# A change to a kernel

A Trainium2 kernel in raw Bass. Each change is traced through the code before it is run; then its result is given, and at the end why.

## The inputs

From the reference program:

~~~python
kernel_name = 'mk_gnn_preln_d4_gnn_r32_9e9c52'
~~~

The reference program's inputs, by name, type and shape:

~~~text
x: float32 [3125, 32]
src: int32 [103125]
dst: int32 [103125]
edge_attr_2: float32 [103125, 2]
edge_attr_3: float32 [103125, 3]
L0_gnn_w: float32 [4, 32, 32]
L0_gnn_fc_w: float32 [1, 64]
L0_gnn_fc_b: float32 [1]
L0_gnn_bias: float32 [32]
L1_gnn_W1_l: float32 [32, 64]
L1_gnn_b1: float32 [64]
L1_gnn_W1_r: float32 [32, 64]
L1_gnn_W2_l: float32 [64, 32]
L1_gnn_b2: float32 [32]
L1_gnn_W2_r: float32 [64, 32]
L2_gnn_g: float32 [32, 96]
L2_gnn_mu: float32 [3, 2]
L2_gnn_sigma: float32 [3, 2]
L2_gnn_root: float32 [32, 32]
L2_gnn_bias: float32 [32]
L3_gnn_stn1_w: float32 [125, 1, 64]
L3_gnn_stn1_b: float32 [64]
L3_gnn_stn2_w: float32 [125, 64, 64]
L3_gnn_stn2_b: float32 [64]
L3_gnn_stn3_w: float32 [64, 64]
L3_gnn_stn3_b: float32 [64]
L3_gnn_stn4_w: float32 [64, 3]
L3_gnn_stn4_b: float32 [3]
L3_gnn_conv_w: float32 [125, 32, 32]
L3_gnn_conv_b: float32 [32]
~~~

## The kernel

This version passes the check below. Parts that the changes do not touch are left out, as marked.

~~~python
from contextlib import ExitStack
import concourse.bass as bass
from concourse import mybir
F32 = mybir.dt.float32
I32 = mybir.dt.int32
BF16 = mybir.dt.bfloat16
ALU = mybir.AluOpType
ACT = mybir.ActivationFunctionType
AX = mybir.AxisListType
P = 128
N = 3125
E = 103125
NB = -(-N // P)
NP = NB * P
NH = NB + 1
HB = 13
STEPS = E // (HB * P) + 1
# ... lines 18 to 21 left out
TB = 32
TB_D = 24
QUARTERS = 4
F = 32
FAR = F + 5 + 64
# ... lines 27 to 29 left out
        self.name, self.chunk, self.words, self.pairs = name, chunk, words, pairs
        self.blocks = 2 * pairs
# ... lines 32 to 42 left out
        self.eng, self.sem, self.n = eng, sem, 0
# ... lines 44 to 62 left out
def stage_setup(nc, g, ins):
    R, D = g.R, g.D
    with ExitStack() as c:
        sb = lambda name, shape, dt: c.enter_context(nc.sbuf_tensor(name, shape, dt))
        sem = lambda name: new_sem(nc, c, name)
# ... lines 68 to 81 left out
        copied = sem("su_copied")
# ... lines 83 to 139 left out
    shape = [P, to.shape[1], HB]
    return nc.vector.tensor_tensor(to[:], g.digits[:, 0:shape[1], :], digit.unsqueeze(1).to_broadcast(shape), ALU.is_equal)
def stage_histogram(nc, g):
    keys = ("src", "dst")
    with ExitStack() as c:
        sb = lambda name, shape, dt: c.enter_context(nc.sbuf_tensor(name, shape, dt))
        sem = lambda name: new_sem(nc, c, name)
# ... lines 147 to 150 left out
        count = [c.enter_context(nc.psum_tensor(f"hi_count_{k}", [P, NH], F32)) for k in keys]
        loaded, steps, split = sem("hi_loaded"), sem("hi_steps"), sem("hi_split")
        onehots, counted = sem("hi_onehots"), sem("hi_counted")
        with nc.Block() as block:
# ... lines 155 to 168 left out
            def _(dve):
# ... lines 170 to 178 left out
                def half(step, slot, k):
                    cols = bass.ds(step * HB, HB)
# ... lines 181 to 192 left out
            def _(pe):
                for cnt in count:
                    nc.tensor.matmul(cnt[:], g.zero_bf[:], g.zero_bf[:, 0:NH], start=True, stop=False)
                with pe.Fori(0, STEPS // 2) as i:
                    for slot in range(4):
                        pe.wait_ge(onehots, i * 4 + (slot + 1))
                        for j in range(HB):
                            last = nc.tensor.matmul(count[slot % 2][:], lo1[slot][:, :, j], hi1[slot][:, :, j],
# ... lines 201 to 207 left out
        sb = lambda name, shape, dt: c.enter_context(nc.sbuf_tensor(name, shape, dt))
        sem = lambda name: new_sem(nc, c, name)
# ... lines 210 to 272 left out
def stage_sort(nc, g, o, ones_weights=None):
    W = o.words
    A = W - 1
    with ExitStack() as c:
        sb = lambda name, shape, dt: c.enter_context(nc.sbuf_tensor(f"so_{o.name}_{name}", shape, dt))
        ps = lambda name, shape: c.enter_context(nc.psum_tensor(f"so_{o.name}_{name}", shape, F32))
        sem = lambda name: new_sem(nc, c, f"so_{o.name}_{name}")
        two = range(2)
        row = [sb(f"row{i}", [P, P * HB], I32) for i in two]
# ... lines 282 to 301 left out
        looks_read, placed, taken = sem("looks_read"), sem("placed"), sem("taken")
        low_in = [sem(f"low_in{i}") for i in two]
        apart_made, lows_made = sem("apart_made"), sem("lows_made")
        scattered = [rows_sem(nc, f"so_{o.name}_scattered{i}") for i in two]
        steps = sem("steps")
        half = STEPS // 2
        sl = None
        spans = [(1, half - 1, 0)]
        if ones_weights is not None:
            sl = Spline(nc, c, g, "p_1", 1, ones_weights.shape[2], g.sums_r64)
            both = sl.o.blocks - 2 - (half - 2)
            assert 0 < both < half - 2
            spans = [(1, 1 + both, 2), (1 + both, half - 1, 1)]
        def block_of(i, b, per, first):
            return i * 2 + b if per == 2 else i + (first + 1)
        with nc.Block() as block:
            @block.sync
            def _(sp):
                def load(step, b):
                    along = lambda of: of[bass.ds(step * (P * HB), P * HB)].rearrange("(a f) -> a f", a=1).to_broadcast([P, P * HB])
                    sp.dma_start(low[b][:], along(g.pad_lo[o.key])).then_inc(low_in[b], 16)
                    sp.dma_start(row[b][:], along(g.pad[o.key])).then_inc(row_in[b], 16)
# ... lines 324 to 337 left out
                for lo, hi, per in spans:
                    with sp.Fori(lo, hi) as i:
                        for b in two:
                            next_load(i * 2 + (b + 2), b)
                            if b < per:
                                sp.wait_ge(sl.spreads, block_of(i, b, per, both) + 1)
# ... lines 344 to 347 left out
            def _(dve):
                ch = Chain(dve, steps)
                def digits(step, b, turn, first):
                    cols = bass.ds(step * HB, HB)
                    dve.wait_ge(row_in[b], turn * 16 + 16)
                    one_hot(nc, g, lo1[b], g.lo[o.key][:, cols])
                    one_hot(nc, g, hi1[b], g.hi[o.key][:, cols]).then_inc(onehots, 1)
                    keys = row[b][:].rearrange("p (e j) -> p e j", j=HB)
                    for j in range(HB):
                        last = nc.vector.scalar_tensor_tensor(same[:, j, :], keys[:, :, j], g.key_f[o.key][:, bass.ds(step * HB + j, 1)],
                                                              g.before[:], ALU.is_equal, ALU.mult, accum_out=rank[b][:, j:j + 1])
                    last.then_inc(row_used, 1)
# ... lines 360 to 363 left out
                    flat = lambda t: t[:].rearrange("p k j -> p (k j)")
                    nc.vector.tensor_tensor_scan(flat(table[b]), flat(g.later), flat(counts), 0.0, ALU.mult, ALU.add).then_inc(tables, 1)
                    dve.wait_ge(tables, step + 1)
                def places(step, b, turn, first):
                    cols = bass.ds(step * HB, HB)
# ... lines 369 to 412 left out
            def _(pe):
                def histograms(step, b):
                    pe.wait_ge(onehots, step + 1)
                    for j in range(HB):
                        last = nc.tensor.matmul(ps_hist[b][:, j, :], lo1[b][:, :, j], hi1[b][:, :, j], start=True, stop=True)
                    last.then_inc(hist, 1)
                def lookups(step, b):
                    pe.wait_ge(tables, step + 1)
                    pe.wait_ge(lows_made, step + 1)
                    for j in range(HB):
                        last = nc.tensor.matmul(ps_look[b][:, j, :], lo_t[b][:, :, j], table[b][:, :, j], start=True, stop=True)
# ... lines 424 to 493 left out
        sb = lambda name, shape, dt=F32: c.enter_context(nc.sbuf_tensor(name, shape, dt))
        sem = lambda name: new_sem(nc, c, name)
# ... lines 496 to 501 left out
        loaded, steps, made, stored = sem("ck_loaded"), sem("ck_steps"), sem("ck_made"), sem("ck_stored")
# ... lines 503 to 526 left out
def stage_spread(nc, g, name, rows, table, width, marks, to):
    o = g.R
    per = o.chunks // P
    with ExitStack() as c:
        sb = lambda nm, shape: c.enter_context(nc.sbuf_tensor(f"{name}_{nm}", shape, F32))
        before, keep, marked, spread = sb("before", [P, width]), sb("keep", [P, per]), sb("marked", [P, per, width]), sb("spread", [P, per, width])
        scattered, got = rows_sem(nc, f"{name}_scattered"), rows_sem(nc, f"{name}_got")
        loaded, held, stored = (new_sem(nc, c, f"{name}_{n}") for n in ("loaded", "held", "stored"))
# ... lines 535 to 558 left out
def stage_collect(nc, g, name, o, sums, width, to):
    with ExitStack() as c:
        got = rows_sem(nc, f"{name}_got")
# ... lines 562 to 568 left out
def stage_collect_quarters(nc, g, name, sums, to):
    o = g.D
    last_row = (o.chunks // QUARTERS - 1) * QUARTERS
    with ExitStack() as c:
        ends = c.enter_context(nc.sbuf_tensor(f"{name}_ends", [P, QUARTERS - 1, F], F32))
        part = c.enter_context(nc.sbuf_tensor(f"{name}_part", [P, NB, F], F32))
        got = rows_sem(nc, f"{name}_got")
        loaded, steps = new_sem(nc, c, f"{name}_loaded"), new_sem(nc, c, f"{name}_steps")
        b3 = [P, NB, F]
        with nc.Block() as block:
# ... lines 579 to 588 left out
            def _(dve):
                ch = Chain(dve, steps)
                dve.wait_ge(loaded, 16)
                for q in range(QUARTERS - 1):
                    ch.step(nc.vector.tensor_mul(part[:], g.crossing[:, q, :].unsqueeze(2).to_broadcast(b3),
                                                 ends[:, q, :].unsqueeze(1).to_broadcast(b3)))
                    if q == 0:
                        dve.wait_ge(got, 16 * NB)
                    ch.step(nc.vector.tensor_add(to[:], to[:], part[:]))
def stage_gaussians(nc, g, mu_in, sigma_in, gauss):
    o = g.D
    per = o.tiles // QUARTERS
    with ExitStack() as c:
        sb = lambda nm, shape, dt=F32: c.enter_context(nc.sbuf_tensor(f"ga_{nm}", shape, dt))
        sem = lambda nm: new_sem(nc, c, f"ga_{nm}")
        rec = sb("rec", [P, o.tiles, o.words], I32)
        mu, scale, diff = sb("mu", [P, 3, 2]), sb("scale", [P, 3, 2]), sb("diff", [P, per, 3, 2])
        loaded, steps, dists, done = sem("loaded"), sem("steps"), sem("dists"), sem("done")
        b4 = [P, per, 3, 2]
        with nc.Block() as block:
            @block.sync
            def _(sp):
                sp.dma_start(rec[:].rearrange("p t w -> p (t w)"), o.rec.rearrange("(p t) w -> p (t w)", p=P)).then_inc(loaded, 16)
                for to, view in ((mu, mu_in), (scale, sigma_in)):
                    sp.dma_start(to[:].rearrange("p k d -> p (k d)"),
                                 view.rearrange("k d -> (k d)").unsqueeze(0).to_broadcast([P, 6])).then_inc(loaded, 16)
                sp.wait_ge(loaded, 48)
            @block.vector
            def _(dve):
# ... lines 618 to 622 left out
                for q in range(QUARTERS):
                    attr = rec[:, q * per:(q + 1) * per, 1:3].bitcast(F32)
# ... lines 625 to 627 left out
                    ch.step(nc.vector.tensor_reduce(gauss[:, :, q, :], diff[:], AX.X, ALU.add))
                dve.sem_inc(dists, 1)
            @block.scalar
            def _(act):
                act.wait_ge(dists, 1)
# ... lines 633 to 683 stand in the diff
    ch.step(nc.vector.tensor_scalar(t.mean[:], t.mean[:], 1.0 / F, None, ALU.mult))
    ch.step(nc.vector.tensor_sub(t.centred[:], g.x[:], b3(t.mean[:])))
    ch.step(nc.vector.tensor_mul(t.square[:], t.centred[:], t.centred[:]))
    ch.step(nc.vector.tensor_reduce(t.var[:], t.square[:], AX.X, ALU.add))
    ch.step(nc.vector.tensor_scalar(t.var[:], t.var[:], 1.0 / F, EPS_LN, ALU.mult, ALU.add))
# ... lines 689 to 695 left out
        sb = lambda nm, shape: c.enter_context(nc.sbuf_tensor(f"{name}_{nm}", shape, F32))
        self.mean, self.var = sb("mean", [P, NB]), sb("var", [P, NB])
# ... lines 698 to 700 left out
def stage_attention_inputs(nc, g, ins):
    with ExitStack() as c:
        sb = lambda name, shape, dt=F32: c.enter_context(nc.sbuf_tensor(name, shape, dt))
        sem = lambda name: new_sem(nc, c, name)
# ... lines 705 to 707 left out
        loaded, steps, zeroed = sem("a0_loaded"), sem("a0_steps"), sem("a0_zeroed")
        full = (NB - 1) * P
        with nc.Block() as block:
            @block.gpsimd
            def _(pool):
                nc.gpsimd.memset(g.x[:], 0.0).then_inc(zeroed, 1)
            @block.sync
            def _(sp):
                sp.dma_start(w[:], ins["L0_gnn_w"].rearrange("h f o -> f h o")).then_inc(loaded, 16)
                sp.dma_start(fc[:], ins["L0_gnn_fc_w"].to_broadcast([F, 2 * F])).then_inc(loaded, 16)
                sp.wait_ge(zeroed, 1)
                sp.dma_start(g.x[:, 0:NB - 1, :], ins["x"][0:full, :].rearrange("(b p) f -> p b f", p=P)).then_inc(loaded, 16)
                sp.dma_start(g.x[0:N - full, NB - 1, :], ins["x"][full:N, :]).then_inc(loaded, 16)
# ... lines 721 to 728 left out
def stage_attention_tables(nc, g, ins):
    with ExitStack() as c:
        sb = lambda name, shape, dt=F32: c.enter_context(nc.sbuf_tensor(name, shape, dt))
        sem = lambda name: new_sem(nc, c, name)
        row = sb("a1_row", [P, NB, FAR])
        near = g.near
        off = sb("a1_off", [P, NB])
        fc_b = sb("a1_fc_b", [P, 1])
        loaded, steps, made, stored = sem("a1_loaded"), sem("a1_steps"), sem("a1_made"), sem("a1_stored")
# ... lines 738 to 755 left out
def stage_attention(nc, g):
    o = g.R
    C8, S, V = o.per_tile, o.chunk, o.vb
    W, parts = 4 * (F + 1), V // P
    with ExitStack() as c:
        sb = lambda name, shape, dt=F32: c.enter_context(nc.sbuf_tensor(f"at_{name}", shape, dt))
        ps = lambda name, shape: c.enter_context(nc.psum_tensor(f"at_{name}", shape, F32))
        sem = lambda name: new_sem(nc, c, f"at_{name}")
# ... lines 764 to 766 left out
        near = [sb(f"near{b}", [P, C8]) for b in two]
# ... lines 768 to 777 left out
        factor, decay, run = ([sb(f"{n}{b}", [F + 1, 4, V]) for b in two] for n in ("factor", "decay", "run"))
        rows = [sb(f"rows{b}", [P, parts, W]) for b in two]
        ps_rows = ps("ps_rows", [P, parts, 256])
# ... lines 781 to 787 left out
        differences, exps, made, scanned, rows_turned, rows_copied, seen = (
            sem(n) for n in ("differences", "exps", "made", "scanned", "rows_turned", "rows_copied", "seen"))
        steps, taken, terms = sem("steps"), sem("taken"), sem("terms")
        turned, shifts, probs, turned_back, spreads, summed, copied = (
            sem(n) for n in ("turned", "shifts", "probs", "turned_back", "spreads", "summed", "copied"))
        rec_v = o.rec.rearrange("(p t) w -> p t w", p=P)
        near_v = g.near_chunk.rearrange("(t c) h -> h t c", c=C8)
        with nc.Block() as block:
            @block.sync
            def _(sp):
# ... lines 798 to 807 left out
                def factors(n, b, turn):
                    cols = bass.ds(n * V, V)
# ... lines 810 to 929 left out
            def _(act):
# ... lines 931 to 942 left out
                def pair(i, first):
                    for b in two:
# ... lines 945 to 960 left out
                        for k in two:
                            half = slice(k * (TB // 2), (k + 1) * (TB // 2))
                            last = nc.scalar.copy(sums[b][:, :, half, :].rearrange("f h t c -> f t h c"), ps_sum[k][:])
                        last.then_inc(copied, 1)
# ... lines 965 to 986 left out
class Spline:
    K = 125
    def __init__(self, nc, c, g, name, fin, fout, sums, stored=None, near=None):
        o = g.R
        self.nc, self.g, self.o, self.fin, self.fout, self.sums = nc, g, o, fin, fout, sums
        self.stored, self.near = stored, near
        self.C8, self.V = o.per_tile, o.vb
        self.parts = self.V // P
        self.XT = 4 if fin > 1 else TB
        self.XS = TB // self.XT
        self.HT = TB // 2
        self.bufs = 2 if near is not None else 1
        width = fin + 3 if near is not None else fin
        sb = lambda nm, shape, dt=F32: c.enter_context(nc.sbuf_tensor(f"{name}_{nm}", shape, dt))
        ps = lambda nm, shape: c.enter_context(nc.psum_tensor(f"{name}_{nm}", shape, F32))
        sem = lambda nm: new_sem(nc, c, f"{name}_{nm}")
        K, C8, V = self.K, self.C8, self.V
        self.w = sb("w", [K, fin, fout])
        self.rec = [sb(f"rec{b}", [P, TB, o.words], I32) for b in range(self.bufs)]
        self.far = [sb(f"far{b}", [P, TB, width]) for b in range(self.bufs)]
        self.shift = [sb(f"shift{b}", [C8, TB, 3]) for b in range(self.bufs)] if near is not None else []
        self.keep = sb("keep", [fout, V])
        self.pos = sb("pos", [P, TB, 3])
        self.up, self.down = sb("up", [P, TB * 3, 5]), sb("down", [P, TB * 3, 5])
        self.pair = sb("pair", [P, TB, 25])
        self.basis = [sb(f"basis{k}", [P, self.HT, K]) for k in range(2)]
        self.lows, self.highs, self.floor, self.roof = (sb(n, [P, 5]) for n in ("lows", "highs", "floor", "roof"))
        self.spread_to = [sb(f"spread{k}", [P, self.XT, fin, C8]) for k in range(2)]
        self.outer = sb("outer", [K, fin, V])
        self.run, self.carry = sb("run", [fout, V]), sb("carry", [fout, 1])
        self.rows = sb("rows", [P, self.parts, fout])
        if fin > 1:
            self.ps_outer = [ps(f"ps_outer{k}", [K, fin, C8]) for k in range(3)]
        else:
            self.ps_outer = [ps("ps_outer", [K, fin, V])]
        self.ps_out = ps("ps_out", [fout, V])
        self.ps_rows = ps("ps_rows", [P, self.parts, fout])
        if near is not None:
            self.ps_shift = ps("ps_shift", [P, TB, 3])
            self.gathered = [rows_sem(nc, f"{name}_gathered{b}") for b in range(2)]
        self.loaded = [sem(f"loaded{b}") for b in range(self.bufs)]
        self.loads = 16 * (1 + (stored is not None) + (near is not None))
        self.const, self.keep_in, self.out = sem("const"), sem("keep_in"), sem("out")
        self.shifts, self.positions, self.bases, self.spreads = sem("shifts"), sem("positions"), sem("bases"), sem("spreads")
        self.products, self.outers, self.made, self.scanned = sem("products"), sem("outers"), sem("made"), sem("scanned")
        self.turned, self.copied, self.seen = sem("turned"), sem("copied"), sem("seen")
        self.rec_v = o.rec.rearrange("(p t) w -> p t w", p=P)
        self.keep_v = o.keep.rearrange("(a v) -> a v", a=1)
    def begin_sync(self, sp, weights):
        sp.dma_start(self.w[:], weights).then_inc(self.const, 16)
    def load(self, sp, m, b):
        sp.dma_start(self.rec[b][:], self.rec_v[:, bass.ds(m * TB, TB), :]).then_inc(self.loaded[b], 16)
        if self.stored is not None:
            sp.dma_start(self.far[b][:], self.stored[:, bass.ds(m * TB, TB), :]).then_inc(self.loaded[b], 16)
        if self.near is not None:
            sp.dma_start(self.shift[b][:], self.near[bass.ds(m * self.V, self.V), :].rearrange("(t c) d -> c t d", c=self.C8)).then_inc(self.loaded[b], 16)
    def begin_vector(self, dve, ch):
# ... lines 1044 to 1051 left out
        dve.sem_inc(self.scanned, 1)
        dve.sem_inc(self.positions, 1)
        dve.sem_inc(self.spreads, 1)
    def points(self, dve, ch, m, b, turn, first=False):
# ... lines 1056 to 1058 left out
        if self.near is not None:
# ... lines 1060 to 1062 left out
            nc.vector.tensor_sub(self.pos[:], self.pos[:], self.ps_shift[:]).then_inc(self.positions, 1)
# ... lines 1064 to 1069 left out
        wide = lambda ap: ap.unsqueeze(1).to_broadcast(b5)
# ... lines 1071 to 1080 left out
        for k in range(2):
            if k == 1 or not first:
                dve.wait_ge(self.products, m * TB + (1 - (1 - k) * self.HT))
# ... lines 1084 to 1089 left out
    def spread(self, dve, m, b, steps):
        nc = self.nc
        bx = [P, self.XT, self.fin, self.C8]
        for s in steps:
            if s >= 2:
                dve.wait_ge(self.products, m * TB + ((s - 1) * self.XT + 1))
            nc.vector.tensor_mul(self.spread_to[s % 2][:], self.far[b][:, s * self.XT:(s + 1) * self.XT, 0:self.fin].unsqueeze(3).to_broadcast(bx),
                                 self.o.mask[:].unsqueeze(1).unsqueeze(1).to_broadcast(bx)).then_inc(self.spreads, 1)
    def scan(self, dve, ch, m):
# ... lines 1099 to 1101 left out
        dve.wait_ge(self.turned, m + 1)
        nc.vector.tensor_tensor_scan(self.run[:], self.keep[:], self.ps_out[:], self.carry[:], ALU.mult, ALU.add).then_inc(self.scanned, 1)
        dve.wait_ge(self.scanned, m + 2)
        ch.step(nc.vector.tensor_copy(self.carry[:], self.run[:, self.V - 1:self.V]))
    def begin_tensor(self, pe):
        pe.wait_ge(self.const, 16)
        pe.sem_inc(self.products, 1)
        pe.sem_inc(self.made, 1)
        pe.sem_inc(self.turned, 1)
# ... lines 1111 to 1115 left out
    def outer_products(self, pe, m):
        ring = len(self.ps_outer)
        for t in range(TB):
# ... lines 1119 to 1122 left out
            if self.fin == 1:
                if t == 0:
                    pe.wait_ge(self.outers, m + 1)
                to = self.ps_outer[0][:, 0, t * self.C8:(t + 1) * self.C8]
            else:
                if t >= ring:
                    pe.wait_ge(self.outers, m * TB + (t - ring + 2))
                to = self.ps_outer[t % ring][:].rearrange("k f c -> k (f c)")
            self.nc.tensor.matmul(to, self.basis[t // self.HT][:, t % self.HT, :],
                                  self.spread_to[(t // self.XT) % 2][:, t % self.XT, :, :].rearrange("p f c -> p (f c)"),
                                  start=True, stop=True).then_inc(self.products, 1)
    def through_weights(self, pe, m):
        pe.wait_ge(self.outers, m + 2 if self.fin == 1 else m * TB + (TB + 1))
        pe.wait_ge(self.scanned, m + 1)
        for f in range(self.fin):
            last = self.nc.tensor.matmul(self.ps_out[:], self.w[:, f, :], self.outer[:, f, :], start=(f == 0), stop=(f == self.fin - 1))
        last.then_inc(self.made, 1)
    def turn(self, pe, m):
        pe.wait_ge(self.scanned, m + 2)
        pe.wait_ge(self.copied, m + 1)
        pe.sem_inc(self.seen, 1)
        for q in range(self.parts):
            last = self.nc.tensor.transpose(self.ps_rows[:, q, :], self.run[:, q * P:(q + 1) * P], self.g.ident[0:self.fout, 0:self.fout])
        last.then_inc(self.turned, 1)
    def load_marks(self, act, m):
        act.dma_start(self.keep[:], self.keep_v[:, bass.ds(m * self.V, self.V)].to_broadcast([self.fout, self.V])).then_inc(self.keep_in, 16)
    def begin_scalar(self, act):
        self.load_marks(act, 0)
        act.sem_inc(self.outers, 1)
        act.sem_inc(self.copied, 1)
        act.sem_inc(self.out, 16)
    def copy_products(self, act, m):
        act.wait_ge(self.made, m + 1)
        if self.fin == 1:
            act.wait_ge(self.products, m * TB + (TB + 1))
            self.nc.scalar.copy(self.outer[:], self.ps_outer[0][:]).then_inc(self.outers, 1)
            return
        for t in range(TB):
            act.wait_ge(self.products, m * TB + (t + 2))
            self.nc.scalar.copy(self.outer[:, :, t * self.C8:(t + 1) * self.C8], self.ps_outer[t % len(self.ps_outer)][:]).then_inc(self.outers, 1)
    def store_rows(self, act, m):
        act.wait_ge(self.turned, m + 2)
        act.wait_ge(self.out, m * 16 + 16)
        self.nc.scalar.copy(self.rows[:], self.ps_rows[:]).then_inc(self.copied, 1)
        act.wait_ge(self.copied, m + 2)
        act.dma_start(self.sums[bass.ds(m * self.V, self.V), :].rearrange("(q p) w -> p q w", p=P), self.rows[:]).then_inc(self.out, 16)
        self.load_marks(act, m + 1)
    def end_scalar(self, act):
        act.wait_ge(self.out, 16 * self.o.blocks + 16)
        act.wait_ge(self.keep_in, 16 * self.o.blocks + 16)
def stage_spline_gathered(nc, g, name, weights, fin, fout, sums, table, near):
    with ExitStack() as c:
        sl = Spline(nc, c, g, name, fin, fout, sums, near=near)
        steps, taken = new_sem(nc, c, f"{name}_steps"), new_sem(nc, c, f"{name}_taken")
        o, two = g.R, range(2)
        with nc.Block() as block:
            @block.sync
            def _(sp):
                sl.begin_sync(sp, weights)
                for b in two:
                    sl.load(sp, b, b)
                with sp.Fori(1, o.pairs) as i:
# ... lines 1185 to 1188 left out
            def _(pool):
                with pool.Fori(0, o.pairs) as i:
                    for b in two:
                        pool.wait_ge(sl.loaded[b], i * sl.loads + sl.loads)
                        pool.sem_inc(taken, 1)
                        for t in range(TB):
                            pool.indirect_dma_start(out=sl.far[b][:, t, :], out_offset=None, in_=table[:, :],
                                                    in_offset=bass.IndirectOffsetOnAxis(ap=sl.rec[b][:, t, 0:1], axis=0)).then_inc(sl.gathered[b], 16)
# ... lines 1197 to 1241 left out
def stage_aggregate(nc, g, name, table, sums, gauss=None, sl=None, sl_from=0, sl_ahead=False, sl_weights=None):
    o = g.D
    Q = QUARTERS
    GT = TB_D // Q
# ... lines 1246 to 1248 left out
    V = GT * o.per_tile
    parts = V // P
    width = 3 * F if gauss is not None else F
    per = o.tiles // Q
    with ExitStack() as c:
        sb = lambda nm, shape, dt=F32: c.enter_context(nc.sbuf_tensor(f"{name}_{nm}", shape, dt))
        ps = lambda nm, shape: c.enter_context(nc.psum_tensor(f"{name}_{nm}", shape, F32))
        sem = lambda nm: new_sem(nc, c, f"{name}_{nm}")
# ... lines 1257 to 1259 left out
        got = [sb(f"got{b}", [P, GT, Q, width]) for b in two]
        mixed = [sb(f"mixed{b}", [P, GT, Q, F]) for b in two] if gauss is not None else got
        run = [sb(f"run{b}", [Q * F, V]) for b in two]
        rows = [sb(f"rows{b}", [P, parts, Q * F]) for b in two]
        ps_sum = [ps(f"ps_sum{b}", [Q * F, V]) for b in two]
        ps_rows = ps("ps_rows", [P, parts, Q * F])
        loaded, out = ([sem(f"{n}{b}") for b in two] for n in ("loaded", "out"))
        gathered = [rows_sem(nc, f"{name}_gathered{b}") for b in two]
        steps, taken, seen = sem("steps"), sem("taken"), sem("seen")
        mixes, summed, scanned, turned, copied = (sem(n) for n in ("mixes", "summed", "scanned", "turned", "copied"))
        rec_v = o.rec.rearrange("(p q t) w -> p q t w", p=P, q=Q)
        loads = 16 * (1 + Q)
        with nc.Block() as block:
            @block.sync
            def _(sp):
                def load(n, b):
                    sp.dma_start(rec[b][:].rearrange("p q t w -> p q (t w)"),
                                 rec_v[:, :, bass.ds(n * GT, GT), :].rearrange("p q t w -> p q (t w)")).then_inc(loaded[b], 16)
                    for q in range(Q):
                        marks = o.keep[bass.ds(n * V + q * (o.chunks // Q), V)]
# ... lines 1280 to 1306 left out
            def _(pool):
                with pool.Fori(0, o.pairs) as i:
                    for b in two:
                        pool.wait_ge(loaded[b], i * loads + loads)
                        pool.sem_inc(taken, 1)
                        for t in range(GT):
                            for q in range(Q):
                                pool.indirect_dma_start(out=got[b][:, t, q, :], out_offset=None, in_=table[:, :],
                                                        in_offset=bass.IndirectOffsetOnAxis(ap=rec[b][:, q, t, 0:1], axis=0)).then_inc(gathered[b], 16)
            @block.tensor
            def _(pe):
                def products(i, b):
                    if gauss is not None:
                        pe.wait_ge(mixes, i * 2 + (b + 1))
                    else:
                        pe.wait_ge(gathered[b], i * (16 * TB_D) + 16 * TB_D)
                    pe.wait_ge(scanned, i * 2 + 1)
                    for t in range(GT):
                        last = nc.tensor.matmul(ps_sum[b][:, t * o.per_tile:(t + 1) * o.per_tile],
                                                mixed[b][:, t, :, :].rearrange("p q f -> p (q f)"), o.mask[:], start=True, stop=True)
                    last.then_inc(summed, 1)
                def transposes(i, b):
                    pe.wait_ge(scanned, i * 2 + (b + 2))
                    pe.wait_ge(copied, i * 2 + (b + 1))
                    pe.sem_inc(seen, 1)
                    for k in range(parts):
                        last = nc.tensor.transpose(ps_rows[:, k, :], run[b][:, k * P:(k + 1) * P], g.ident[:])
                    last.then_inc(turned, 1)
# ... lines 1335 to 1359 left out
            def _(dve):
                ch = Chain(dve, steps)
                def sums_of(i, b):
                    if gauss is not None:
# ... lines 1364 to 1367 left out
                        to = mixed[b][:].rearrange("p t q f -> p (t q) f")
# ... lines 1369 to 1444 left out
def stage_nodes(nc, g, name, biases, work, stores=()):
    with ExitStack() as c:
        sb = lambda nm, shape: c.enter_context(nc.sbuf_tensor(f"{name}_{nm}", shape, F32))
        sem = lambda nm: new_sem(nc, c, f"{name}_{nm}")
        rows = [sb(f"bias{k}", [P, view.shape[0]]) for k, view in enumerate(biases)]
        t = NormBuffers(nc, c, name)
        loaded, steps, finished, stored, act_in, act_out = (
            sem(n) for n in ("loaded", "steps", "finished", "stored", "act_in", "act_out"))
        calls = []
        with nc.Block() as block:
            @block.sync
            def _(sp):
                for to, view in zip(rows, biases):
                    sp.dma_start(to[:], view.unsqueeze(0).to_broadcast([P, view.shape[0]])).then_inc(loaded, 16)
# ... lines 1459 to 1464 left out
            def _(dve):
# ... lines 1466 to 1468 left out
                def act_in_place(ap, func):
                    calls.append((ap, func))
                    dve.sem_inc(act_in, 1)
                    dve.wait_ge(act_out, len(calls))
                work(ch, rows, act_in_place, t)
                dve.sem_inc(finished, 1)
# ... lines 1475 to 1479 left out
def layers(nc, g, ins, out):
# ... lines 1481 to 1493 left out
    c, sb = scope()
    with c:
        g.near = sb("l0_near", [P, NB, 4])
        g.spline_h, tmp = sb("l3_h1", [P, NB, 64]), sb("l3_tmp1", [P, NB, 64])
        stage_collect(nc, g, "c_p1", g.R, g.sums_r64, 64, g.spline_h)
        def work(ch, rows, act, t):
            spline_mean(ch, g.spline_h[:], rows[0][:], 64)
            elu(ch, act, g.spline_h[:], tmp[:])
            ch.step(nc.vector.tensor_mul(g.spline_h[:], g.spline_h[:], per_node(g.valid[:], 64)))
# ... lines 1503 to 1518 stand in the diff
            layernorm(ch, nc, g, t, g.h[:], act)
        stage_nodes(nc, g, "n_l0", [ins["L0_gnn_bias"]], work, [(node_rows(g.table_32), g.h[:])])
    cs = ExitStack()
    with cs:
        sl = Spline(nc, cs, g, "p_2", 64, 64, g.sums_r64, stored=g.far_64)
        beside = 2 * g.D.pairs // 3
        assert 2 + 3 * beside == g.R.blocks
        stage_aggregate(nc, g, "g_l1", g.table_32, g.sums_d, sl=sl, sl_from=1, sl_ahead=True, sl_weights=ins["L3_gnn_stn2_w"])
        c, sb = scope()
        with c:
# ... lines 1529 to 1546 stand in the diff
            stage_aggregate(nc, g, "g_l1d", g.table_32, g.sums_d, sl=sl, sl_from=beside + 2, sl_ahead=True)
            stage_collect_quarters(nc, g, "c_l1d", g.sums_d, got)
            def work(ch, rows, act, t):
                ch.step(nc.vector.tensor_mul(got[:], got[:], per_node(g.D.inv_degree[:], F)))
                ch.step(nc.vector.tensor_add(got[:], got[:], bc(rows[0][:], F)))
                ch.step(nc.vector.tensor_add(got[:], got[:], both[:, :, F:2 * F]))
                ch.step(nc.vector.tensor_add(g.x[:], g.x[:], got[:]))
                layernorm(ch, nc, g, t, g.h[:], act)
            stage_nodes(nc, g, "n_l1d", [ins["L1_gnn_b2"]], work)
        c, sb = scope()
        with c:
            gauss = sb("l2_gauss", [P, g.D.tiles // QUARTERS, QUARTERS, 3])
# ... lines 1559 to 1573 stand in the diff
            ch.step(nc.vector.tensor_add(got[:], got[:], bc(rows[0][:], F)))
            ch.step(nc.vector.tensor_add(g.x[:], g.x[:], got[:]))
            layernorm(ch, nc, g, t, g.h[:], act)
        stage_nodes(nc, g, "n_l2b", [ins["L2_gnn_bias"]], work)
    c, sb = scope()
    with c:
        hid, t3 = sb("l3_hid", [P, NB, 64]), sb("l3_t3", [P, NB, 3])
# ... lines 1581 to 1598 stand in the diff
                ch.step(nc.vector.tensor_copy(row[:, :, F:F + 3], t3[:]))
            stage_nodes(nc, g, "n_p4", [ins["L3_gnn_stn4_b"]], work, [(node_rows(g.table_35), row[:]), (node_rows(g.shift_table), t3[:])])
        stage_spread(nc, g, "s_shift", t3, g.shift_table, 3, g.shift_marks, g.shift_chunk)
        stage_spline_gathered(nc, g, "p_3", ins["L3_gnn_conv_w"], F, F, g.sums_r32, g.table_35, g.shift_chunk)
        c2, sb2 = scope()
        with c2:
            got = sb2("l3_got", [P, NB, F])
            stage_collect(nc, g, "c_p3", g.R, g.sums_r32, F, got)
# ... lines 1607 to 1609 left out
            full = (NB - 1) * P
# ... lines 1611 to 1613 left out
def build(nc, ins, out):
# ... lines 1615 to 1618 left out
    with ExitStack() as c:
        dram = lambda name, shape, dt=F32: nc.dram_tensor(name, shape, dt, kind="Internal").ap()
        sb = lambda name, shape, dt=F32: c.enter_context(nc.sbuf_tensor(name, shape, dt))
# ... lines 1622 to 1633 left out
        V = g.R.chunks
# ... lines 1635 to 1650 left out
        g.ident, g.below, g.before = sb("ident", [P, P]), sb("below", [P, P]), sb("before", [P, P])
# ... lines 1652 to 1654 left out
        g.degree = {k: sb(f"degree_{k}", [P, NH]) for k in ("src", "dst")}
        stage_setup(nc, g, ins)
        with ExitStack() as cs:
            sbs = lambda name, shape, dt=F32: cs.enter_context(nc.sbuf_tensor(name, shape, dt))
            cols = STEPS * HB
# ... lines 1660 to 1670 left out
        g.att_w, g.att = sb("att_w", [F, 8]), sb("att", [P, NB, 8])
# ... lines 1672 to 1692 left out
~~~

## The check

Each version is built for the chip and then run in the instruction-level simulator with its race detector on. The run must end, and the outputs must be finite and agree with the reference within bounds. A version can fail by a data race, a semaphore race, a deadlock, NaN or inf, wrong values, a read of memory that it has not written, or a refusal by the build. The simulator fills memory that was never written with NaN and refuses most reads of bytes that still belong to an earlier tile. The race detector takes semaphore waits and drains, with what follows from them, as order. Queue order serves between TensorE's matmuls and transposes, except in the row-tile case below; on another engine it does not order a compute instruction's write after an earlier compute instruction's read, whatever the distance. It also counts as data races, when nothing orders them, two engines on one PSUM bank and 32-partition quadrant, reads included; two matmuls from different row tiles of one tiling mode into one bank and quadrant; and two Pool instructions in which different Q7 cores both read or both write the same 16 partitions, the cores being counted from each operand's start partition. A wait on an engine's compute instruction covers its earlier compute instructions. Most reads of SBUF or PSUM bytes last written under another tensor's name are refused, padding included.

## Change 1, to the kernel above

~~~diff
--- before.py
+++ after.py
@@ -633,51 +633,83 @@
                 flat = gauss[:].rearrange("p t q k -> p (t q k)")
                 nc.scalar.activation(flat, flat, ACT.Exp, scale=-0.5).then_inc(done, 1)
                 act.wait_ge(done, 1)
-def stage_dense(nc, g, name, src, k, weights, width, dst, weight_parts):
-    G5 = 5
+def stage_dense(nc, g, name, src, k, width, dst, weight_parts):
+    per = P // k
+    groups = -(-NB // per)
+    wave = min(4, 512 // (per * width))
+    waves = [range(a, min(a + wave, groups)) for a in range(0, groups, wave)]
+    RING = 3
+    blocks = lambda q: min(per, NB - q * per)
     with ExitStack() as c:
         sb = lambda nm, shape, dt=F32: c.enter_context(nc.sbuf_tensor(f"{name}_{nm}", shape, dt))
         sem = lambda nm: new_sem(nc, c, f"{name}_{nm}")
-        rows = sb("rows", [P, G5, k])
-        cols = sb("cols", [k, G5, P])
-        ps_t = [c.enter_context(nc.psum_tensor(f"{name}_ps_t{i}", [k, 4, P], F32)) for i in range(2)]
-        ps_o = c.enter_context(nc.psum_tensor(f"{name}_ps_o", [P, G5, width], F32))
-        loaded, staged, turned, copied, done, taken, seen = (
-            sem(n) for n in ("loaded", "staged", "turned", "copied", "done", "taken", "seen"))
+        wide = sb("wide", [per * k, per * width])
+        cols = sb("cols", [per * k, groups, P])
+        ps_t = [c.enter_context(nc.psum_tensor(f"{name}_ps_t{i}", [per * k, wave, P], F32)) for i in range(RING)]
+        ps_o = [c.enter_context(nc.psum_tensor(f"{name}_ps_o{i}", [P, wave, per * width], F32)) for i in range(RING)]
+        zeroed, loaded, turned, copied, done, taken = (
+            sem(n) for n in ("zeroed", "loaded", "turned", "copied", "done", "taken"))
         with nc.Block() as block:
             @block.sync
             def _(sp):
-                for to, view in weight_parts:
-                    sp.dma_start(to, view).then_inc(loaded, 16)
-                if weight_parts:
-                    sp.wait_ge(loaded, 16 * len(weight_parts))
+                sp.wait_ge(zeroed, 1)
+                for r in range(per):
+                    for row, col, view in weight_parts:
+                        h, w = view.shape
+                        sp.dma_start(wide[r * k + row:r * k + row + h, r * width + col:r * width + col + w], view).then_inc(loaded, 16)
+                sp.wait_ge(loaded, 16 * per * len(weight_parts))
             @block.vector
             def _(dve):
-                with dve.Fori(0, NB // G5) as i:
-                    nc.vector.tensor_copy(rows[:], src[:, bass.ds(i * G5, G5), 0:k]).then_inc(staged, 1)
-                    dve.wait_ge(done, i + 1)
-                    nc.vector.tensor_copy(dst[:, bass.ds(i * G5, G5), :], ps_o[:]).then_inc(taken, 1)
-                    dve.wait_ge(taken, i + 1)
+                nc.vector.memset(wide[:], 0.0).then_inc(zeroed, 1)
+                flat = dst[:].rearrange("p b w -> p (b w)")
+                for n, qs in enumerate(waves):
+                    dve.wait_ge(done, n + 1)
+                    full = [q for q in qs if blocks(q) == per]
+                    if full:
+                        last = nc.vector.tensor_copy(flat[:, full[0] * per * width:(full[-1] + 1) * per * width],
+                                                     ps_o[n % RING][:, 0:len(full), :].rearrange("p q w -> p (q w)"))
+                    if len(full) < len(qs):
+                        q = qs[-1]
+                        last = nc.vector.tensor_copy(flat[:, q * per * width:NB * width],
+                                                     ps_o[n % RING][:, len(full), 0:blocks(q) * width])
+                    last.then_inc(taken, 1)
             @block.tensor
             def _(pe):
-                if weight_parts:
-                    pe.wait_ge(loaded, 16 * len(weight_parts))
-                with pe.Fori(0, NB // G5) as i:
-                    pe.wait_ge(staged, i + 1)
-                    pe.sem_inc(seen, 1)
-                    for j in range(G5):
-                        last = nc.tensor.transpose(ps_t[j // 4][:, j % 4, :], rows[:, j, :], g.ident[:])
+                rows = src[:].rearrange("p b k -> p (b k)")
+                def transposes(n):
+                    if n >= RING:
+                        pe.wait_ge(copied, n - RING + 1)
+                    for at, q in enumerate(waves[n]):
+                        words = blocks(q) * k
+                        last = nc.tensor.transpose(ps_t[n % RING][0:words, at, :], rows[:, q * per * k:q * per * k + words], g.ident[:])
                     last.then_inc(turned, 1)
-                    pe.wait_ge(copied, i + 1)
-                    for j in range(G5):
-                        last = nc.tensor.matmul(ps_o[:, j, :], cols[:, j, :], weights, start=True, stop=True)
+                def products(n):
+                    pe.wait_ge(copied, n + 1)
+                    if n >= RING:
+                        pe.wait_ge(taken, n - RING + 1)
+                    for at, q in enumerate(waves[n]):
+                        m = blocks(q)
+                        last = nc.tensor.matmul(ps_o[n % RING][:, at, 0:m * width], cols[0:m * k, q, :], wide[0:m * k, 0:m * width],
+                                                start=True, stop=True)
                     last.then_inc(done, 1)
+                for n in range(min(2, len(waves))):
+                    transposes(n)
+                pe.wait_ge(loaded, 16 * per * len(weight_parts))
+                for n in range(len(waves)):
+                    products(n)
+                    if n + 2 < len(waves):
+                        transposes(n + 2)
             @block.scalar
             def _(act):
-                with act.Fori(0, NB // G5) as i:
-                    act.wait_ge(turned, i + 1)
-                    nc.scalar.copy(cols[:, 0:4, :], ps_t[0][:])
-                    nc.scalar.copy(cols[:, 4:5, :], ps_t[1][:, 0:1, :]).then_inc(copied, 1)
+                for n, qs in enumerate(waves):
+                    act.wait_ge(turned, n + 1)
+                    full = [q for q in qs if blocks(q) == per]
+                    if full:
+                        last = nc.scalar.copy(cols[:, full[0]:full[-1] + 1, :], ps_t[n % RING][:, 0:len(full), :])
+                    if len(full) < len(qs):
+                        words = blocks(qs[-1]) * k
+                        last = nc.scalar.copy(cols[0:words, qs[-1], :], ps_t[n % RING][0:words, len(full), :])
+                    last.then_inc(copied, 1)
 def layernorm(ch, nc, g, t, out, act):
     b3 = lambda ap: ap.unsqueeze(2).to_broadcast([P, NB, F])
     ch.step(nc.vector.tensor_reduce(t.mean[:], g.x[:], AX.X, ALU.add))
@@ -1503,16 +1535,16 @@
         stage_nodes(nc, g, "n_p1", [ins["L3_gnn_stn1_b"]], work)
         stage_attention_inputs(nc, g, ins)
         stage_nodes(nc, g, "n_in", [], lambda ch, rows, act, t: layernorm(ch, nc, g, t, g.h[:], act))
-        stage_dense(nc, g, "d_att", g.h, F, g.att_w[:], 8, g.att, [])
+        stage_dense(nc, g, "d_att", g.h, F, 8, g.att, [(0, 0, g.att_w[:])])
         stage_attention_tables(nc, g, ins)
         stage_spread(nc, g, "s_near", g.near, g.near_table, 4, g.near_marks, g.near_chunk)
     stage_attention(nc, g)
     c, sb = scope()
     with c:
-        got, normed, w, mean = sb("l0_got", [P, NB, 4 * (F + 1)]), sb("l0_normed", [P, NB, 4 * F]), sb("l0_w", [4 * F, F]), sb("l0_mean", [P, NB, F])
+        got, normed, mean = sb("l0_got", [P, NB, 4 * (F + 1)]), sb("l0_normed", [P, NB, 4 * F]), sb("l0_mean", [P, NB, F])
         stage_collect(nc, g, "c_att", g.R, g.att_sums, 4 * (F + 1), got)
         stage_attention_mean(nc, g, got, normed)
-        stage_dense(nc, g, "d_l0", normed, 4 * F, w[:], F, mean, [(w[:], ins["L0_gnn_w"].rearrange("h f o -> (h f) o"))])
+        stage_dense(nc, g, "d_l0", normed, 4 * F, F, mean, [(0, 0, ins["L0_gnn_w"].rearrange("h f o -> (h f) o"))])
         def work(ch, rows, act, t):
             ch.step(nc.vector.scalar_tensor_tensor(g.x[:], mean[:], 0.25, g.x[:], ALU.mult, ALU.add))
             ch.step(nc.vector.tensor_add(g.x[:], g.x[:], bc(rows[0][:], F)))
@@ -1529,18 +1561,18 @@
             got, hid, both = sb("l1_got", [P, NB, F]), sb("l1_hid", [P, NB, 64]), sb("l1_both", [P, NB, 64])
             c2, sb2 = scope()
             with c2:
-                cat, w1, w2, y = sb2("l1_cat", [P, NB, 2 * F]), sb2("l1_w1", [64, 64]), sb2("l1_w2", [64, 64]), sb2("l1_y", [P, NB, F])
+                cat, y = sb2("l1_cat", [P, NB, 2 * F]), sb2("l1_y", [P, NB, F])
                 stage_collect_quarters(nc, g, "c_l1", g.sums_d, got)
                 def work(ch, rows, act, t):
                     ch.step(nc.vector.tensor_mul(cat[:, :, 0:F], got[:], per_node(g.D.inv_degree[:], F)))
                     ch.step(nc.vector.tensor_copy(cat[:, :, F:2 * F], g.h[:]))
                 stage_nodes(nc, g, "n_l1a", [], work)
-                stage_dense(nc, g, "d_l1a", cat, 64, w1[:], 64, hid, [(w1[0:F, :], ins["L1_gnn_W1_l"]), (w1[F:2 * F, :], ins["L1_gnn_W1_r"])])
+                stage_dense(nc, g, "d_l1a", cat, 64, 64, hid, [(0, 0, ins["L1_gnn_W1_l"]), (F, 0, ins["L1_gnn_W1_r"])])
                 def work(ch, rows, act, t):
                     ch.step(nc.vector.tensor_add(hid[:], hid[:], bc(rows[0][:], 64)))
                     ch.step(nc.vector.tensor_scalar(hid[:], hid[:], 0.0, None, ALU.max))
                 stage_nodes(nc, g, "n_l1b", [ins["L1_gnn_b1"]], work)
-                stage_dense(nc, g, "d_l1b", hid, 64, w2[:], 64, both, [(w2[:, 0:F], ins["L1_gnn_W2_l"]), (w2[:, F:2 * F], ins["L1_gnn_W2_r"])])
+                stage_dense(nc, g, "d_l1b", hid, 64, 64, both, [(0, 0, ins["L1_gnn_W2_l"]), (0, F, ins["L1_gnn_W2_r"])])
                 def work(ch, rows, act, t):
                     ch.step(nc.vector.tensor_mul(y[:], both[:, :, 0:F], per_node(g.valid[:], F)))
                 stage_nodes(nc, g, "n_l1c", [], work, [(node_rows(g.table_32), y[:])])
@@ -1559,15 +1591,15 @@
             stage_gaussians(nc, g, ins["L2_gnn_mu"], ins["L2_gnn_sigma"], gauss)
             c2, sb2 = scope()
             with c2:
-                three, w = sb2("l2_three", [P, NB, 3 * F]), sb2("l2_w", [F, 3 * F])
-                stage_dense(nc, g, "d_l2", g.h, F, w[:], 3 * F, three, [(w[:], ins["L2_gnn_g"])])
+                three = sb2("l2_three", [P, NB, 3 * F])
+                stage_dense(nc, g, "d_l2", g.h, F, 3 * F, three, [(0, 0, ins["L2_gnn_g"])])
                 stage_nodes(nc, g, "n_l2", [], lambda ch, rows, act, t: None, [(node_rows(g.table_96), three[:])])
             stage_aggregate(nc, g, "g_l2", g.table_96, g.sums_d, gauss=gauss, sl=sl, sl_from=2 * beside + 2)
     c, sb = scope()
     with c:
-        got, w, res = sb("l2_got", [P, NB, F]), sb("l2_w2", [F, F]), sb("l2_res", [P, NB, F])
+        got, res = sb("l2_got", [P, NB, F]), sb("l2_res", [P, NB, F])
         stage_collect_quarters(nc, g, "c_l2", g.sums_d, got)
-        stage_dense(nc, g, "d_l2b", g.h, F, w[:], F, res, [(w[:], ins["L2_gnn_root"])])
+        stage_dense(nc, g, "d_l2b", g.h, F, F, res, [(0, 0, ins["L2_gnn_root"])])
         def work(ch, rows, act, t):
             ch.step(nc.vector.tensor_mul(got[:], got[:], per_node(g.D.inv_degree[:], F)))
             ch.step(nc.vector.tensor_add(got[:], got[:], res[:]))
@@ -1581,18 +1613,18 @@
         stage_collect(nc, g, "c_p2", g.R, g.sums_r64, 64, hid)
         c2, sb2 = scope()
         with c2:
-            tmp, hid2, w3, w4 = sb2("l3_tmp2", [P, NB, 64]), sb2("l3_hid2", [P, NB, 64]), sb2("l3_w3", [64, 64]), sb2("l3_w4", [64, 3])
+            tmp, hid2 = sb2("l3_tmp2", [P, NB, 64]), sb2("l3_hid2", [P, NB, 64])
             row = sb2("l3_row", [P, NB, F + 3])
             def work(ch, rows, act, t):
                 spline_mean(ch, hid[:], rows[0][:], 64)
                 elu(ch, act, hid[:], tmp[:])
             stage_nodes(nc, g, "n_p2", [ins["L3_gnn_stn2_b"]], work)
-            stage_dense(nc, g, "d_p3", hid, 64, w3[:], 64, hid2, [(w3[:], ins["L3_gnn_stn3_w"])])
+            stage_dense(nc, g, "d_p3", hid, 64, 64, hid2, [(0, 0, ins["L3_gnn_stn3_w"])])
             def work(ch, rows, act, t):
                 ch.step(nc.vector.tensor_add(hid2[:], hid2[:], bc(rows[0][:], 64)))
                 elu(ch, act, hid2[:], tmp[:])
             stage_nodes(nc, g, "n_p3", [ins["L3_gnn_stn3_b"]], work)
-            stage_dense(nc, g, "d_p4", hid2, 64, w4[:], 3, t3, [(w4[:], ins["L3_gnn_stn4_w"])])
+            stage_dense(nc, g, "d_p4", hid2, 64, 3, t3, [(0, 0, ins["L3_gnn_stn4_w"])])
             def work(ch, rows, act, t):
                 ch.step(nc.vector.tensor_add(t3[:], t3[:], bc(rows[0][:], 3)))
                 ch.step(nc.vector.tensor_copy(row[:, :, 0:F], g.h[:]))
~~~

### Trace

1. The diff, hunk by hunk.
 - `stage_dense`: drops the `weights` argument, `rows`, `staged` and `seen`. It adds `wide`, a larger `cols`, three `ps_t`, three `ps_o` and `zeroed`, and unrolled waves replace the `Fori` loops.
 - `d_att` and `d_l0`: the weight arrives as a part (row, column, view); `w` goes from the `l0` scope.
 - `d_l1a` and `d_l1b`: `w1` and `w2` go; two parts each.
 - `d_l2` and `d_l2b`: `w` and `w2` go.
 - `d_p3` and `d_p4`: `w3` and `w4` go.

2. Shapes. `N = 3125` gives `NB = 25`.
 - k=32, width 8 (`d_att`): per 4, groups 7, wave 4, waves {0..3} and {4..6}; `blocks(6)` = 1.
 - k=64, width 64: per 2, groups 13, `wave = min(4, 512 // 128)` = 4, so four waves, the last being {12}, with `blocks(12)` = 1.
 - k=128, width 32: per 1, groups 25, wave 4, seven waves.
 - k=32, width 96: per 4, wave `512 // 384` = 1, seven waves.
 - k=64, width 3: per 2, wave 4.

3. Is the block-diagonal product right? For k=64, the transpose takes `rows[:, q*128 : q*128+words]`, which is two blocks side by side. Output partitions 0..63 hold block 2q and 64..127 hold block 2q+1. `wide` has the weight at rows r·64 and columns r·64, with zeros elsewhere. Columns 0..63 of the product are therefore block 2q and columns 64..127 are block 2q+1. The copy to `flat[:, q*128...]` matches `p (b w)`. At q = 12, words = 64 and m = 1, so the product uses `cols[0:64, 12, :]` and `wide[0:64, 0:64]`, and the copy fills 1536..1600 = 25·64. Values hold.

4. Does `wide` hold written bytes in order? `memset(wide[:], 0.0).then_inc(zeroed, 1)` precedes `sp.wait_ge(zeroed, 1)` and then the DMAs. `L1_gnn_W1_l` and `W1_r` take rows 0 and F. `W2_l` and `W2_r` take columns 0 and F. With per 2 that makes 4 DMAs and 64 increments, which equals `16 * per * len(weight_parts)`. PE waits for the full 64 before `products`, so no partial count is used. For `d_att` the source is `g.att_w` in SBUF, [32, 8], and the four destination partition ranges begin at 0, 32, 64 and 96. Closed.

5. Ring semaphores, k=64, four waves. PE issues T0 and T1, waits on `loaded`, then runs P0, T2, P1, T3, P2, P3. T2 uses slot 2 for the first time. T3 uses slot 0 after `copied >= 1`, which ACT posts after wave 0's copy. P3 waits `copied >= 4` and `taken >= 1`, and `taken` 1 comes after DVE has read `ps_o[0]`. DVE waits `done >= n+1` before each read. With seven waves, T6 waits `copied >= 4`; P3 has already waited for that value. P6 waits `taken >= 4`, reachable once P3 is done. No cycle appears. ACT's two copies in a ragged wave increment only on the last, and a wait on an engine's compute instruction covers its earlier compute instructions.

6. Does a bank carry two engines at once? Each wave of `ps_t` at wave 4 is 4·128·4 = 2048 bytes, exactly one bank, and each transpose writes 512 bytes of it. `ps_o` for k=64, width 64 is also 4·128·4 = 2048 bytes. For `d_att`, `ps_o` is 512 bytes per tensor, so whether three of them share a bank depends on placement. The printed Spline keeps three `ps_outer` tensors of half a bank for fin = 32 and lets PE fill one while ACT reads another, which is consistent with bank-sized slots. That is not needed for what follows.

7. PSUM space. The old dense stage had two `ps_t` and one `ps_o`, three tensors. The new one has `RING = 3` of each, six. Who else holds PSUM during a call? `sl = Spline(nc, cs, g, "p_2", 64, 64, ...)` enters its tensors into `cs`, and `d_l1a`, `d_l1b` and `d_l2` are called inside `with cs:`, with `sl=sl` used again afterwards in `g_l1d` and `g_l2`. The Spline's tensors are therefore live throughout.

8. Spline sizes need C8 = `o.per_tile` of `g.R`, whose defining line is left out. A matmul into `ps_outer` of fin·C8 = 64·C8 fp32 columns must fit 512, so C8 ≤ 8. Could it be 4? The asserts test it.
 - `STEPS` = 103125 // 1664 + 1 = 62, half = 31, and `0 < both < half - 2` gives 31 < R.blocks < 60.
 - `2 + 3 * beside == g.R.blocks` with `beside = 2 * D.pairs // 3`.
 - `V = 6 * per_tile` for D must divide into 128-column transposes, and 64 gives V = 384, parts 3. Chunks of 2 edges then number at most about (103125 + 3125)/2 = 53125, or 831 tiles. At 24 per block that is 35 blocks, rounded to 36, so pairs 18, beside 12, R.blocks 38.
 - Chunks of 16 edges for R number at most about (103125 + 15·3125)/16 = 9375, or 1172 tiles of 8. At 32 per block that is 37, rounded to 38.
 
 The two agree at C8 = 8, provided capacity is sized that way. `ps_rows` as `[P, parts, 256]` in attention, one full bank at parts = 2, also fits V = 256.

9. Sum for `d_l1a`, in bytes per partition, with C8 = 8.
 - Spline: three `ps_outer` of 64·8·4 = 2048 → 6144; `ps_out` 256·4 = 1024; `ps_rows` 2·64·4 = 512. Total 7680.
 - Dense: three `ps_t` of 2048 = 6144; three `ps_o` of 2048 = 6144. Total 12288.
 - Together 19968, against 16384 per partition.
 
 By whole banks it is 5 + 6 = 11 against the 8 that the Trainium skill's PSUM page gives. The old stage needed 5 + 3 = 8, and the aggregate stage needs 5 + `ps_sum` ×2 + `ps_rows` = 8, so the prior layout filled PSUM exactly in banks.

10. Could a smaller C8 escape? With C8 = 4 and tight byte packing, Spline would be 3072 + 512 + 256 = 3840, and 3840 + 12288 = 16128 would fit. That needs both an unlikely C8 and packing by bytes. With bank-sized slots the count is 11 for any C8. Packing by bytes would also have put half-bank `ps_outer` tensors of `p_3` in one bank under PE and ACT at once, which the check counts as a race and which the passing version does not show. The escape closes.

11. Remaining places. `d_att` has no other printed PSUM holder, and `d_l0`, `d_l2b`, `d_p3` and `d_p4` lie outside `cs`; six banks fit there. `d_l2` inside `cs` has six tensors too, 5 + 6 again. SBUF: `cols` grows to 25·128·4 = 12800 bytes for `d_l0`; the stage's total cannot be formed from the printed lines.

12. Weighing. Arithmetic, ring waits and weight loads hold. The certain fault is PSUM space: six dense tensors beside the five of the open `p_2` Spline, first met at `d_l1a` while the kernel is built. It precedes any execution. The forecast is a build refusal for lack of PSUM space.

Verdict before the run: the build refuses it (chance of passing: 3 in 100).

### Result

The version was refused by the build.

~~~text
AssertionError: ran out of PSUM while allocating tensor d_l1a_ps_o0 (dt.float32[128, 4, 128])
  line 1722, in kernel: build(nc, args, out)
  line 1704, in build: layers(nc, g, ins, out)
  line 1570, in layers: stage_dense(nc, g, "d_l1a", cat, 64, 64, hid, [(0, 0, ins["L1_gnn_W1_l"]), (F, 0, ins["L1_gnn_W1_r"])])
  line 649, in stage_dense: ps_o = [c.enter_context(nc.psum_tensor(f"{name}_ps_o{i}", [P, wave, per * width], F32)) for i in range(RING)]
~~~

## Trying a fix

Step 9 of the trace found this fault. The allocation of `d_l1a_ps_o0` is refused because the five `p_2` tensors and three `ps_t` tensors already take all 8 banks. Three banks must serve the whole dense stage: two for `ps_t` and one for `ps_o`.

~~~diff
--- before.py
+++ after.py
@@ -639,5 +639,5 @@
     wave = min(4, 512 // (per * width))
     waves = [range(a, min(a + wave, groups)) for a in range(0, groups, wave)]
-    RING = 3
+    RING, OUTS = 2, 1
     blocks = lambda q: min(per, NB - q * per)
     with ExitStack() as c:
@@ -647,5 +647,5 @@
         cols = sb("cols", [per * k, groups, P])
         ps_t = [c.enter_context(nc.psum_tensor(f"{name}_ps_t{i}", [per * k, wave, P], F32)) for i in range(RING)]
-        ps_o = [c.enter_context(nc.psum_tensor(f"{name}_ps_o{i}", [P, wave, per * width], F32)) for i in range(RING)]
+        ps_o = [c.enter_context(nc.psum_tensor(f"{name}_ps_o{i}", [P, wave, per * width], F32)) for i in range(OUTS)]
         zeroed, loaded, turned, copied, done, taken = (
             sem(n) for n in ("zeroed", "loaded", "turned", "copied", "done", "taken"))
@@ -668,9 +668,9 @@
                     if full:
                         last = nc.vector.tensor_copy(flat[:, full[0] * per * width:(full[-1] + 1) * per * width],
-                                                     ps_o[n % RING][:, 0:len(full), :].rearrange("p q w -> p (q w)"))
+                                                     ps_o[n % OUTS][:, 0:len(full), :].rearrange("p q w -> p (q w)"))
                     if len(full) < len(qs):
                         q = qs[-1]
                         last = nc.vector.tensor_copy(flat[:, q * per * width:NB * width],
-                                                     ps_o[n % RING][:, len(full), 0:blocks(q) * width])
+                                                     ps_o[n % OUTS][:, len(full), 0:blocks(q) * width])
                     last.then_inc(taken, 1)
             @block.tensor
@@ -686,9 +686,9 @@
                 def products(n):
                     pe.wait_ge(copied, n + 1)
-                    if n >= RING:
-                        pe.wait_ge(taken, n - RING + 1)
+                    if n >= OUTS:
+                        pe.wait_ge(taken, n - OUTS + 1)
                     for at, q in enumerate(waves[n]):
                         m = blocks(q)
-                        last = nc.tensor.matmul(ps_o[n % RING][:, at, 0:m * width], cols[0:m * k, q, :], wide[0:m * k, 0:m * width],
+                        last = nc.tensor.matmul(ps_o[n % OUTS][:, at, 0:m * width], cols[0:m * k, q, :], wide[0:m * k, 0:m * width],
                                                 start=True, stop=True)
                     last.then_inc(done, 1)
~~~

Five Spline banks and three dense banks make 8, also at `d_l1b` and `d_l2`. `transposes(n)` waits for `copied >= n - 1`, which `products(n - 2)` has already awaited. `products(n)` waits for `taken >= n`, which follows `done` n, so no cycle forms. The larger `cols` may still exhaust SBUF, and the build had not yet reached the later stages. Nothing had run either, so a hidden ordering fault at the end of a block stays possible. A pass is likely. Chance of passing: 83 in 100.

The patched version passed the check.

The run confirms that a stage with two `ps_t` and one `ps_o` builds and passes; it was not run on a chip. The patch cures the shortage with the old tensor counts and keeps the waves and the block-diagonal weight. It gives up the third `ps_t` and the overlap of filling one `ps_o` while DVE reads another, also at calls outside `with cs:`, where six banks would likely fit.

## Why change 1 failed

PSUM has eight banks of 2 KiB per partition, by the Trainium skill's PSUM page, and a tensor holds its space until the scope that entered it closes. Whole-bank placement is an inference that the message supports: with 8 chunks per tile, packed bytes would be 7680 + 6144 + 2048 = 15872, under 16384. The passing kernel was protected by its three dense tensors, since 5 + 3 = 8.

On a chip. The build refuses this version, so no program exists and nothing reaches a chip.

The trace in hindsight. The forecast was right. Steps 7 and 9 decided it. Step 8's value of 8 chunks per tile rests on left-out lines and assumed chunk capacities. Step 10's dismissal of byte packing was an inference. The message supports it, since byte packing at that size would have failed only at `ps_o1`. `d_l2` in step 11 has the same 5 + 6; that build never got there, and in the patched version it needs 5 + 3. The patched version also keeps the wave code and the weight loads traced in steps 3 and 4, and the waits of step 5 with shorter rings.

To carry over. When a change adds PSUM tensors to a shared stage function, count whole banks at each call site together with every tensor held by a scope still open around the call, including those that an object's constructor entered.
